# A change to a kernel

A Trainium2 kernel in raw Bass. Each change is traced through the code before it is run; then its result is given, and at the end why.

## The inputs

From the reference program:

~~~python
kernel_name = 'mk_gnn_resnorm_d4_gnn_r16_6ea98e'
~~~

The reference program's inputs, by name, type and shape:

~~~text
x: float32 [6250, 256]
src: int32 [100000]
dst: int32 [100000]
edge_weight: float32 [100000]
edge_weight1: float32 [100000, 1]
L0_gnn_W: float32 [512, 256]
L0_gnn_b: float32 [256]
L1_gnn_W1: float32 [256, 256]
L1_gnn_att_src1: float32 [4, 64]
L1_gnn_att_dst1: float32 [4, 64]
L1_gnn_b1: float32 [256]
L1_gnn_W2: float32 [256, 64]
L1_gnn_att_src2: float32 [1, 64]
L1_gnn_att_dst2: float32 [1, 64]
L1_gnn_b2: float32 [64]
L1_gnn_Wf: float32 [64, 256]
L1_gnn_bf: float32 [256]
L2_gnn_weight: float32 [256, 256]
L2_gnn_bias: float32 [256]
L3_gnn_W1: float32 [256, 256]
L3_gnn_b1: float32 [256]
L3_gnn_W2: float32 [256, 256]
L3_gnn_b2: float32 [256]
L3_gnn_W3: float32 [256, 256]
L3_gnn_b3: float32 [256]
L3_gnn_mw1: float32 [1, 8]
L3_gnn_mb1: float32 [8]
L3_gnn_mw2: float32 [8, 1]
L3_gnn_mb2: float32 [1]
~~~

## The kernel

This version passes the check below. Parts that the changes do not touch are left out, as marked.

~~~python
import itertools
import math
from collections import namedtuple
from contextlib import ExitStack, contextmanager
import numpy as np
import concourse.bass as bass
from concourse import mybir
P = 128
RING = 16
HALF = RING // 2
BUFS = 4
BATCH = 4
ONEHOTS = 8
AHEAD = 16
WITHIN = 2
COPIES = 4
# ... lines 17 to 34 left out
    blocks = 2 * math.ceil((nodes + P) / P / 2)
# ... lines 36 to 42 left out
    g.rows = math.ceil(g.nodes / P)
# ... lines 44 to 60 left out
def tiles_of(stack, nc):
    def sbuf(name, shape, dtype=FP32):
        return stack.enter_context(nc.sbuf_tensor(f"{name}_{nc.next_id()}", shape, dtype))
    def psum(name, shape=(P, 512), dtype=FP32):
        return stack.enter_context(nc.psum_tensor(f"{name}_{nc.next_id()}", list(shape), dtype))
    return sbuf, psum
def aggregate(nc, g, table, features, weights, heads, first_pass, softmax=False):
# ... lines 68 to 72 left out
    loops = g.tiles // RING
    with ExitStack() as stack:
        sbuf, psum = tiles_of(stack, nc)
        rows = sbuf("rows", [P, RING, table.shape[1]])
# ... lines 77 to 279 left out
def copy_sums(block, act, s, j, b, runs, zeros):
# ... lines 281 to 287 left out
    block.nc.scalar.copy(here, zeros).then_inc(s.cleared, 1)
class ScaledBlock:
    names = ("loaded", "own_loaded", "turned", "left_ready", "multiplied", "used", "finished", "stored")
# ... lines 291 to 294 left out
        self.own_rows, self.left = sbuf("own_rows", [P, g.features]), sbuf("left", [P, 2, P])
        self.biased, self.out = sbuf("biased", [P, g.features]), sbuf("out", [P, g.features])
        self.turned, self.product = psum("turned"), psum("product")
    def sync_start(self, sync, s):
        sync.dma_start(self.own_rows[:], self.own[0:P, :]).then_inc(s.own_loaded, 16)
        sync.dma_start(self.factor[:], by_rows(self.factor_dram)).then_inc(s.loaded, 16)
        sync.dma_start(self.bias[:], on_all(self.bias_dram)).then_inc(s.loaded, 16)
        sync.sem_inc(s.stored, 16)
    def sync(self, sync, s, j, b, following):
        if following is not None:
            sync.wait_ge(s.turned, j + 2)
            sync.dma_start(self.own_rows[:], self.own[nodes_of(following), :]).then_inc(s.own_loaded, 16)
# ... lines 307 to 313 stand in the diff
        pe.wait_ge(s.loaded, 32)
    def pe_first(self, pe, s, j, b, runs):
        matmul, identity = self.nc.tensor.matmul, self.g.identity[:]
        pe.wait_ge(s.own_loaded, j * 16 + 16)
        pe.wait_ge(s.added, runs)
        pe.wait_ge(s.left_ready, j + 1)
        for c in range(2):
            to = by_chunk(self.turned)[:, c, :]
            matmul(to, self.own_rows[:, c * P:(c + 1) * P], identity, start=c == 0, stop=False)
            done = matmul(to, identity, self.g.acc[:, c, nodes_of(b)], start=False, stop=c == 1)
        done.then_inc(s.turned, 1)
    def pe_second(self, pe, s, j, b):
# ... lines 326 to 334 left out
    def act_first(self, act, s, j, b, runs, zeros):
# ... lines 336 to 338 left out
        self.nc.scalar.copy(self.g.acc[:, :, nodes_of(b)], zeros).then_inc(s.cleared, 1)
    def act_second(self, act, s, j, b):
        act.wait_ge(s.used, j + 2)
        act.wait_ge(s.stored, j * 16 + 16)
# ... lines 343 to 356 left out
class WeightedBlock:
    names = ("loaded", "sums_ready", "multiplied", "used", "turned", "x_ready", "left_ready", "projected", "biased",
             "finished", "stored", "kept", *Normalised.names)
# ... lines 360 to 364 left out
        self.sums, self.left = sbuf("sums", [P, 2, P]), sbuf("left", [P, 2, P])
        self.biased_rows = sbuf("biased", [P, g.features])
        self.out = sbuf("out", [P, g.features])
        self.product, self.turned, self.projected = psum("product"), psum("turned"), psum("projected")
        self.normalised = Normalised(nc, g, sbuf)
    def sync_start(self, sync, s):
        for n, (tile, dram) in enumerate(zip((self.factor, self.bias, self.next_factor, self.next_bias), self.drams)):
            sync.dma_start(tile[:], on_all(dram) if n % 2 else by_rows(dram)).then_inc(s.loaded, 16)
        sync.sem_inc(s.stored, 16)
    def sync(self, sync, s, b, final=False):
        sync.wait_ge(s.x_ready, b + 2)
        sync.dma_start(self.keep[nodes_of(b), :], x_of(self.g, b)).then_inc(s.kept, 16)
# ... lines 377 to 384 stand in the diff
        pe.sem_inc(s.projected, 1)
        pe.wait_ge(s.loaded, 64)
    def pe_first(self, pe, s, b, runs):
        matmul, to = self.nc.tensor.matmul, self.product[:, 0:self.g.features]
        pe.wait_ge(s.used, b + 1)
        pe.wait_ge(s.sums_ready, b + 1)
        for c in range(2):
            matmul(to, self.sums[:, c, :], self.factor[:, c, :], start=c == 0, stop=False)
        matmul(to, self.g.identity[:], x_of(self.g, b), start=False, stop=True).then_inc(s.multiplied, 1)
    def pe_second(self, pe, s, b):
        pe.wait_ge(s.normal_ready, b + 1)
        pe.wait_ge(s.left_ready, b + 1)
# ... lines 397 to 412 left out
    def act_first(self, act, s, b, runs, zeros):
        copy_sums(self, act, s, b, b, runs, zeros)
        self.normalised.act(act, s, b)
    def act_second(self, act, s, b):
# ... lines 417 to 423 left out
        act.wait_ge(s.stored, b * 16 + 16)
# ... lines 425 to 446 left out
class LastBlock:
    names = ("own_loaded", "sums_ready", "multiplied", "used", "kept", *Normalised.names)
# ... lines 449 to 455 left out
    def sync_start(self, sync, s):
        sync.dma_start(self.own_rows[:], self.own[0:P, :]).then_inc(s.own_loaded, 16)
        sync.sem_inc(s.kept, 16)
    def sync(self, sync, s, j, b, following):
        if following is not None:
            sync.wait_ge(s.multiplied, j + 2)
            sync.dma_start(self.own_rows[:], self.own[nodes_of(following), :]).then_inc(s.own_loaded, 16)
        count = min(P, max(0, self.g.nodes - b * P))
        if count:
            sync.wait_ge(s.normal_ready, j + 1)
            sync.dma_start(self.output[nodes_of(b, count), :], self.normalised.normal[0:count, :]
                           ).then_inc(s.kept, 16)
    def sync_end(self, sync, s):
        sync.wait_ge(s.kept, 16 * (math.ceil(self.g.nodes / P) + 1))
# ... lines 470 to 484 left out
    def act_first(self, act, s, j, b, runs, zeros):
        copy_sums(self, act, s, j, b, runs, zeros)
# ... lines 487 to 491 left out
    def dve_first(self, dve, s, j, b):
        x = x_of(self.g, b)
        dve.wait_ge(s.kept, self.stores_before(j) * 16 + 16)
# ... lines 495 to 502 left out
def edge_pass(nc, g, table, weights, kind, **fields):
    loops, batches = g.tiles // RING, RING // BATCH
    with ExitStack() as stack:
        sbuf, psum = tiles_of(stack, nc)
        rows = sbuf("rows", [P, RING, g.features])
        onehots = sbuf("onehots", [P, AHEAD, P])
        index = sbuf("index", [P, RING], INT32)
        zeros = sbuf("zeros", [P, 2, P])
        banks = [psum(f"bank{h}") for h in range(2)]
        ends = kind(nc, g, sbuf, psum, **fields)
        gathered_names = [f"gathered{k}" for k in range(RING)]
        with phase(nc, "index_ready", "issued", "landed", "onehot_ready", "summed", "added", "cleared",
# ... lines 515 to 519 left out
                    for k in range(RING):
                        if k % HALF == 0:
                            pool.wait_ge(s.index_ready, i * 2 + (k // HALF + 1))
                        if k % BATCH == 0:
                            pool.wait_ge(s.summed, i * batches + (k // BATCH + 1))
                            pool.sem_inc(s.issued, 1)
                        nc.gpsimd.indirect_dma_start(
                            rows[:, k, :], None, table,
                            bass.IndirectOffsetOnAxis(ap=index[:, k:k + 1], axis=0),
                        ).then_inc(gathered[k], 16)
            @block.sync
            def _(sync):
# ... lines 532 to 539 stand in the diff
                def next_indices(i, half):
                    for k in range(half * HALF, (half + 1) * HALF):
                        act.wait_ge(gathered[k], i * 16 + 16)
                    act.sem_inc(s.landed, 1)
                    nc.scalar.copy(index[:, half * HALF:(half + 1) * HALF],
                                   g.source[:, bass.ds(i * RING + (RING + half * HALF), HALF)]
                                   ).then_inc(s.index_ready, 1)
                for half in range(2):
                    nc.scalar.copy(index[:, half * HALF:(half + 1) * HALF],
                                   g.source[:, half * HALF:(half + 1) * HALF]).then_inc(s.index_ready, 1)
                ends.act_start(act, s)
                act.wait_ge(s.cleared, 1)
                for i in range(WITHIN):
                    next_indices(i, 0)
                    next_indices(i, 1)
                with act.Fori(WITHIN, loops) as i:
                    ends.act_first(act, s, i - WITHIN, i * 2 + 2, zeros[:])
# ... lines 557 to 563 stand in the diff
            def _(pe):
                pe.sem_inc(s.summed, batches)
                def multiply(i, k):
                    h, first, final = k // HALF, k % HALF == 0, k % HALF == HALF - 1
                    if first:
                        pe.wait_ge(s.added, i * 2 + (h + 1))
                    pe.wait_ge(gathered[k], i * 16 + 16)
                    if k % BATCH == 0:
                        pe.wait_ge(s.onehot_ready, i * batches + (k // BATCH + 1))
                    for c in range(2):
                        done = nc.tensor.matmul(by_chunk(banks[h])[:, c, :], rows[:, k, c * P:(c + 1) * P],
                                                onehots[:, k, :], start=first and c == 0, stop=final and c == 1)
                    if k % BATCH == BATCH - 1:
                        done.then_inc(s.summed, 1)
                for i in range(WITHIN):
                    for k in range(RING):
                        multiply(i, k)
                ends.pe_start(pe, s)
                with pe.Fori(WITHIN, loops) as i:
                    for k in range(RING):
                        multiply(i, k)
                        if k == 3:
                            ends.pe_first(pe, s, i - WITHIN, i * 2 + 2)
                        if k == 9:
# ... lines 588 to 594 stand in the diff
            @block.vector
            def _(dve):
                def make(i, half):
                    for k in range(half * HALF, (half + 1) * HALF):
                        if k % BATCH == 0:
                            dve.wait_ge(s.summed, i * batches + (k // BATCH + 1))
                        tile = bass.ds(i * RING + k, 1)
                        made = nc.vector.tensor_scalar(onehots[:, k, :], g.iota[:], g.half_offset[:, tile],
                                                       weights[:, 0, tile], ALU.is_equal, ALU.mult)
                        if k % BATCH == BATCH - 1:
                            made.then_inc(s.onehot_ready, 1)
                def add(h, base, summed, before):
# ... lines 607 to 621 left out
                    if b is not None:
                        dve.wait_ge(s.cleared, b + 2)
                    add(0, base[1], i * batches + (batches + HALF // BATCH), i * 2 + 2)
                    if b is not None:
                        ends.dve_second(dve, s, b)
                nc.vector.memset(zeros[:], 0.0).then_inc(s.cleared, 1)
                nc.vector.memset(banks[1][:, 0:2 * P], 0.0).then_inc(s.added, 1)
                for i in range(WITHIN):
                    turn(i, bases(i))
                ends.dve_start(dve, s)
                with dve.Fori(WITHIN, loops) as i:
                    turn(i, bases(i), i - WITHIN)
# ... lines 634 to 645 stand in the diff
        free = lowest - 1
        gap = GROUP_TURNS // len(these)
        for at, b in enumerate(these):
            turns[n * GROUP_TURNS + 1 + at * gap].append(b)
    final = list(range(free, g.untouched - 1, -1))
    for at, b in enumerate(final):
        turns[g.turns - 1 - at].append(b)
    rest = list(range(g.turns - WITHIN, min(free + 1, g.untouched)))
    return turns, rest
def dense_pass(nc, g, table, weights, kind, **fields):
    loops, batches = g.turns, RING // BATCH
    steps_of_group = g.rows
# ... lines 658 to 680 left out
    with ExitStack() as stack:
        sbuf, psum = tiles_of(stack, nc)
        rows = sbuf("rows", [P, RING, g.features])
        onehots = sbuf("onehots", [P, AHEAD, P])
        index = sbuf("index", [P, RING], INT32)
        zeros = g.ahead[:].rearrange("p (c n) -> p c n", n=P)
# ... lines 687 to 691 left out
        ends = kind(nc, g, sbuf, psum, **fields)
        gathered_names = [f"gathered{k}" for k in range(RING)]
        with phase(nc, "index_ready", "issued", "landed", "onehot_ready", "summed", "added", "cleared",
# ... lines 695 to 739 left out
            def _(act):
# ... lines 741 to 747 left out
                def first(j, b, runs):
                    if group_of(b):
                        act.wait_ge(s.group_added, group_of(b))
                    ends.act_first(act, s, j, b, runs, zeros)
# ... lines 752 to 821 left out
            def _(dve):
# ... lines 823 to 850 left out
                nc.vector.memset(zeros, 0.0).then_inc(s.cleared, 1)
# ... lines 852 to 877 left out
class AttentionBlock:
# ... lines 879 to 954 left out
    def act_clear(self, act, s, b, zeros):
# ... lines 956 to 960 left out
        self.nc.scalar.copy(self.g.acc[0:self.lanes, 0:self.chunks, nodes_of(b)],
                            zeros[0:self.lanes, 0:self.chunks, :]).then_inc(s.cleared, 1)
# ... lines 963 to 1006 left out
                                     ).then_inc(s.divided, 1)
class FirstAttentionBlock(AttentionBlock):
    names = ("stored", *AttentionBlock.names)
    def __init__(self, nc, g, sbuf, psum, own, features, heads, feature_bias, factor, store):
        super().__init__(nc, g, sbuf, psum, own, features, heads, feature_bias, True)
        self.factor, self.store, self.columns = factor, store, store.shape[1]
        self.out = sbuf("out", [P, self.columns])
    def sync_begin(self, sync, s):
        self.sync_start(sync, s)
        sync.sem_inc(s.stored, 16)
    def sync_store(self, sync, s, b):
# ... lines 1018 to 1024 stand in the diff
        pe.wait_ge(s.used, b + 1)
        for c in range(self.chunks):
            done = self.nc.tensor.matmul(self.product[:, 0:self.columns], self.left[:, c, :],
                                         self.factor[:, c, 0:self.columns], start=c == 0,
                                         stop=c == self.chunks - 1)
        done.then_inc(s.multiplied, 1)
    def act_begin(self, act, s):
        self.act_start(act, s)
        act.sem_inc(s.used, 1)
        act.wait_ge(s.loaded, 16 * self.chunks)
    def act_late(self, act, s, b):
        act.wait_ge(s.multiplied, b + 2)
        act.wait_ge(s.stored, b * 16 + 16)
# ... lines 1038 to 1047 left out
class SecondAttentionBlock(AttentionBlock):
    names = ("kept", "x_ready", *AttentionBlock.names, *Normalised.names)
    def __init__(self, nc, g, sbuf, psum, own, features, heads, feature_bias, factor, bias, store):
        super().__init__(nc, g, sbuf, psum, own, features, heads, feature_bias, False)
        self.factor_dram, self.bias_dram, self.store = factor, bias, store
        self.factor, self.bias = sbuf("factor", [features, g.features]), sbuf("bias", [P, g.features])
        self.normalised = Normalised(nc, g, sbuf)
    def sync_begin(self, sync, s):
        self.sync_start(sync, s)
        sync.dma_start(self.factor[:], self.factor_dram).then_inc(s.loaded, 16)
        sync.dma_start(self.bias[:], on_all(self.bias_dram)).then_inc(s.loaded, 16)
        sync.sem_inc(s.kept, 16)
    def sync_store(self, sync, s, b):
# ... lines 1061 to 1067 stand in the diff
    def pe_third(self, pe, s, b):
        to = self.product[:, 0:self.g.features]
        pe.wait_ge(s.left_ready, b + 2)
        pe.wait_ge(s.used, b + 1)
        self.nc.tensor.matmul(to, self.left[:, 0, :], self.factor[:], start=True, stop=False)
        self.nc.tensor.matmul(to, self.g.identity[:], x_of(self.g, b), start=False, stop=True
                              ).then_inc(s.multiplied, 1)
    def act_begin(self, act, s):
        self.act_start(act, s)
        act.sem_inc(s.x_ready, 1)
        act.wait_ge(s.loaded, 48)
    def act_late(self, act, s, b):
# ... lines 1080 to 1088 left out
    def dve_late(self, dve, s, b):
        dve.wait_ge(s.x_ready, b + 1)
        dve.wait_ge(s.kept, b * 16 + 16)
# ... lines 1092 to 1100 left out
def attention_pass(nc, g, table, kind, inside, **fields):
    loops, batches, per_half = g.tiles // RING, RING // BATCH, HALF // BATCH
    with ExitStack() as stack:
        sbuf, psum = tiles_of(stack, nc)
        ends = kind(nc, g, sbuf, psum, own=table, **fields)
        features, heads, chunks, width = ends.features, ends.heads, ends.chunks, ends.width
        share, lanes, folded = features // heads, ends.lanes, ends.folded
        rows = sbuf("rows", [P, RING, table.shape[1]])
# ... lines 1109 to 1113 left out
        zeros = sbuf("zeros", [P, 2, P])
# ... lines 1115 to 1127 left out
        with phase(nc, "index_ready", "issued", "landed", "onehot_ready", "summed", "added", "cleared", "scaled",
# ... lines 1129 to 1147 left out
            def _(sync):
# ... lines 1149 to 1162 left out
                for n in range(2):
                    load_half(0, n)
                ends.sync_begin(sync, s)
                for n in range(2, 4):
                    load_half(0, n)
                for i in range(WITHIN + 1):
                    if i == WITHIN:
                        ends.sync_own(sync, s, 0)
                    load_half(i, 4)
                    load_half(i, 5)
                with sync.Fori(WITHIN + 1, loops - 1) as i:
                    ends.sync_own(sync, s, i - WITHIN)
# ... lines 1175 to 1185 stand in the diff
                def exponentials(i, batch):
                    act.wait_ge(s.exponent_ready, i * batches + (batch + 1))
                    nc.scalar.activation(weight_bank[:, batch, :, :], exponent[:, batch, :, :], ACT.Exp
                                         ).then_inc(s.weight_ready, 1)
                    kept = (rows[:, batch * BATCH:(batch + 1) * BATCH, features:features + 1] if folded
                            else edge_weight[:, batch, :, :])
                    nc.scalar.activation(kept, exponent[:, batch, :, :], ACT.Exp).then_inc(s.weight_kept, 1)
                    if batch % 2 == 1:
                        at = batch // 2 * HALF
                        nc.scalar.copy(index[:, at:at + HALF], g.source[:, bass.ds(i * RING + (RING + at), HALF)]
                                       ).then_inc(s.index_ready, 1)
                def turn(i, b=None, late=None):
# ... lines 1198 to 1204 left out
                    if b is not None:
                        ends.act_clear(act, s, b, zeros)
                    if late is not None:
                        ends.act_late(act, s, late)
                    exponentials(i, 3)
                    if late is not None:
                        ends.act_later(act, s, late)
                for half in range(2):
                    nc.scalar.copy(index[:, half * HALF:(half + 1) * HALF],
                                   g.source[:, half * HALF:(half + 1) * HALF]).then_inc(s.index_ready, 1)
                for i in range(WITHIN):
                    turn(i)
                ends.act_begin(act, s)
                act.wait_ge(s.cleared, 1)
# ... lines 1219 to 1231 stand in the diff
                pe.sem_inc(s.summed, batches)
                def shares(i, n):
                    if not inside:
                        return
                    h = n % 2
                    pe.wait_ge(s.from_window_ready, i * 2 + (n + 1))
                    pe.wait_ge(share_loaded[h], i * 16 + 16 * (n // 2 + 1))
                    if not (isinstance(i, int) and 2 * i + n < 2):
                        pe.wait_ge(s.exponent_ready, i * batches + (n - 1) * per_half)
                    for k in range(HALF):
                        done = nc.tensor.matmul(share_banks[h][:, k, :], from_window[:, h, k, :],
                                                window_share[:, h, :], start=True, stop=True)
# ... lines 1244 to 1264 left out
                        if k % HALF == BATCH - 1:
                            shares(i, k // HALF + 1)
                        if late is not None and k == 2:
                            ends.pe_third(pe, s, late)
                        if b is not None and k == 7:
                            ends.pe_first(pe, s, b, i * 2 + 2)
                        if b is not None and k == 13:
                            ends.pe_second(pe, s, b)
                shares(0, 0)
                for i in range(WITHIN):
                    turn(i)
                ends.pe_start(pe, s)
# ... lines 1277 to 1285 stand in the diff
            def _(dve):
                def exponents(i, batch):
                    slots = slice(batch * BATCH, (batch + 1) * BATCH)
                    for k in range(slots.start, slots.stop):
                        dve.wait_ge(gathered[k], i * 16 + 16)
                    if inside:
                        dve.wait_ge(s.shared, i * 2 + (batch // per_half + 1))
                        at = batch % per_half * BATCH
                        d = share_banks[batch // per_half][:, at:at + BATCH, :]
                    else:
                        d = g.alpha[:, 0:heads, bass.ds(i * RING + batch * BATCH, BATCH)].rearrange("p h i -> p i h")
                    to, rest = exponent[:, batch, :, :], bound[:]
# ... lines 1298 to 1358 left out
                nc.vector.memset(zeros[:], 0.0).then_inc(s.cleared, 1)
                for n in range(2):
                    turned_onehots(0, n)
                if not folded and inside:
                    nc.vector.memset(g.z, 0.0)
                nc.vector.memset(banks[1][:, 0:(chunks + 1) * P], 0.0).then_inc(s.added, 1)
                ends.dve_prepare(dve, s)
                for i in range(WITHIN):
                    turn(i)
                turn(WITHIN, 0)
                with dve.Fori(WITHIN + 1, loops) as i:
                    turn(i, i - WITHIN, i - (WITHIN + 1))
# ... lines 1371 to 1381 stand in the diff
        sbuf, psum = tiles_of(stack, nc)
        x_window = sbuf("x_window", [P, 2, g.features])
        source_row = sbuf("source_row", [P, 2, HALF, P], INT32)
        values = sbuf("values", [P, 2, HALF, 3])
        onehots = sbuf("onehots", [P, BUFS, P])
        same_source = sbuf("same_source", [P, BUFS, P])
        scrap = sbuf("scrap", [P, HALF, P])
        repeats = sbuf("repeats", [P, 2, HALF])
        moved = sbuf("moved", [P, 2, HALF])
        index = sbuf("index", [P, 2, HALF], INT32)
        cross = sbuf("cross", [P, BUFS, P])
        rows = sbuf("rows", [P, HALF, g.features])
# ... lines 1394 to 1404 left out
        with phase(nc, "kept", "x_loaded0", "x_loaded1", "row_loaded0", "row_loaded1", "own", "index_ready",
# ... lines 1406 to 1410 left out
            def _(pool):
                if first_pass:
                    pool.wait_ge(g.support_zeroed, 16 * 2 * HALF)
                for slot in range(HALF):
                    for part in range(2):
                        pool.dma_start(spare[slot, part], zeros[:, 0:P]).then_inc(scattered[slot], 16)
# ... lines 1417 to 1431 left out
                        ).then_inc(scattered[k % HALF], 16)
                for slot in range(HALF):
                    pool.wait_ge(scattered[slot], 16 * (g.tiles // HALF + 2))
                pool.wait_ge(s.index_ready, g.tiles // HALF + 1)
            @block.sync
            def _(sync):
                later, fifth = [], g.blocks // 5
                if first_pass:
                    x_rows = g.x_dram.rearrange("(b p) f -> p b f", p=P)
                    later += [(g.x[:, b:b + fifth, :], x_rows[:, b:b + fifth, :]) for b in range(0, g.blocks, fifth)]
                    for n, dram in scratch.items():
                        target = dram.rearrange("(p i) v -> p (i v)", p=P)
                        for at in range(0, g.tiles * n, zeros.shape[1]):
                            to = min(at + zeros.shape[1], g.tiles * n)
                            later.append((target[:, at:to], zeros[:, 0:to - at]))
                    later += [(g.half_offset_dram[:], g.half_offset[:]),
                              (g.half_base_float_dram[:], g.half_base_float[:])]
                def tail(i):
                    if not first_pass:
                        return
                    sync.wait_ge(s.tail_used, i + 1)
                    sync.dma_start(tail_row[:], g.key_row[0:1, bass.ds(i * (TAIL_BATCH * P), width)]
                                   .to_broadcast([P, width])).then_inc(s.tail_loaded, 16)
                matrix_steps = g.matrix.rearrange("(i q p n) a -> p i q (n a)", i=g.tiles // RING, p=P, n=GROUP)
                def zero(i, q):
                    if first_pass:
                        sync.dma_start(matrix_steps[:, bass.ds(i, 1), q, :].rearrange("p i n -> p (i n)"),
                                       zeros[:, 0:GROUP]).then_inc(g.matrix_zeroed, 16)
                def loads(i):
                    tail(i)
# ... lines 1462 to 1473 left out
                for i, (out, in_) in enumerate(later):
                    loads(i)
                    sync.dma_start(out, in_).then_inc(s.kept, 16)
                with sync.Fori(len(later), g.tiles // RING) as i:
                    loads(i)
                if later:
                    sync.wait_ge(s.kept, 16 * len(later))
# ... lines 1481 to 1642 left out
def write_matrix(nc, g, pool, first, count):
    for n in range(first, first + count):
        at = g.turns * RING - g.tail + n
        nc.gpsimd.indirect_dma_start(
            g.matrix, bass.IndirectOffsetOnAxis(ap=g.matrix_index[:, at:at + 1], axis=0),
            g.matrix_value[:, at:at + 1], None,
            bounds_check=g.matrix.shape[0] - 1, oob_is_err=False).then_inc(g.matrix_written, 16)
# ... lines 1650 to 1697 left out
def set_up(nc, g, t, support, zeros):
    with ExitStack() as stack:
# ... lines 1700 to 1719 left out
        tail_dst, later = sbuf("tail_dst", [P, tail_tiles]), sbuf("later", [P, tail_tiles])
# ... lines 1721 to 1726 left out
        hid = t.L3_gnn_mw2.shape[0]
        with phase(nc, "loaded", "iota", "own", "relu", "added", "gated", "kept",
                   "turned", "wide", "zeros_ready", "keyed", "keys_kept") as (block, s):
            @block.sync
            def _(sync):
                for out, dram in ((g.source[:, 0:g.tiles], t.src_tile),
# ... lines 1733 to 1738 left out
                    sync.dma_start(out, dram).then_inc(s.loaded, 16)
                for at, param in ((0, t.L3_gnn_mw1), (hid, t.L3_gnn_mb1), (2 * hid, t.L3_gnn_mw2),
                                  (3 * hid, t.L3_gnn_mb2)):
                    n = hid if at < 3 * hid else 1
                    sync.dma_start(mlp[:, at:at + n], param.rearrange("a b -> (a b)").unsqueeze(0).to_broadcast([P, n])
                                   if len(param.shape) == 2 else param.unsqueeze(0).to_broadcast([P, n])
                                   ).then_inc(s.loaded, 16)
                sync.wait_ge(s.keyed, 1)
                lead = no_key.shape[1]
# ... lines 1748 to 1754 left out
                sync.dma_start(row[g.key_row.shape[1] - P:].unsqueeze(0), no_key[:, 0:P]).then_inc(s.keys_kept, 16)
# ... lines 1756 to 1761 left out
            def _(act):
                act.wait_ge(s.loaded, 16 * 12)
                act.wait_ge(s.zeros_ready, 1)
                for n in range(COPIES):
                    flat = support[n].rearrange("n f -> (n f)")
                    size = flat.shape[0] // parts
                    for part in range(parts):
                        target = flat[part * size:(part + 1) * size].rearrange("(p z) -> p z", p=P)
                        act.dma_start(target, zeros).then_inc(g.support_zeroed, 16)
# ... lines 1771 to 1782 left out
            def _(pe):
                pe.wait_ge(s.kept, 1)
# ... lines 1785 to 1790 left out
            def _(dve):
                link = linker(dve, s.own)
                nc.vector.memset(zeros, 0.0).then_inc(s.zeros_ready, 1)
# ... lines 1794 to 1831 left out
                for n in range(1, GROUPS):
                    link(nc.vector.tensor_scalar(later[:], tail_dst[:], g.nodes - n * GROUP - 0.5,
                                                 float((g.rows * P + 1) * GROUP), ALU.is_lt, ALU.mult))
                    link(nc.vector.tensor_tensor(entry, entry, later[:], ALU.add))
                link(nc.vector.tensor_scalar(later[:], tail_dst[:], g.nodes - 0.5, SKIPPED, ALU.is_gt, ALU.mult))
# ... lines 1837 to 1845 left out
                nc.vector.scalar_tensor_tensor(entry, later[:], outside[:, 0:1], entry, ALU.add, ALU.add)
# ... lines 1847 to 1853 left out
                nc.vector.tensor_reduce(small[:, 2:3], g.reset[:], AXX, ALU.min).then_inc(s.kept, 1)
# ... lines 1855 to 1886 left out
        after, totals = psum("after")[:, 0:g.blocks], psum("totals")[:, 0:g.blocks]
# ... lines 1888 to 1936 left out
        ends = sbuf("ends", [P, columns])
# ... lines 1938 to 1967 left out
        rows = sbuf("rows", [P, RING, heads])
# ... lines 1969 to 1997 left out
def store_edges(nc, g, pairs):
    with phase(nc, "stored") as (block, s):
        @block.sync
        def _(sync):
            for dram, tile in pairs:
                sync.dma_start(dram, tile, allow_slow_non_contiguous=True).then_inc(s.stored, 16)
            sync.wait_ge(s.stored, 16 * len(pairs))
# ... lines 2005 to 2220 left out
def lay_out_weights(nc, g, exponents, inverse, spare, heads, planes):
    rows = max(r for r in range(1, P + 1) if g.tiles % r == 0)
# ... lines 2223 to 2225 left out
    with ExitStack() as stack:
# ... lines 2227 to 2229 left out
        with phase(nc, "product", "stored", "loaded", "turned", "copied") as (block, s):
            jobs = [(h, n) for h in range(heads) for n in range(groups)]
            @block.sync
            def _(sync):
                sync.wait_ge(s.product, 1)
                for h in range(heads):
                    sync.dma_start(planes[h].rearrange("(p i) -> p i", p=P), product[:, h, :]).then_inc(s.stored, 16)
                sync.wait_ge(s.stored, 16 * heads)
# ... lines 2238 to 2264 left out
def combine(nc, g, spec):
# ... lines 2266 to 2279 left out
    with ExitStack() as stack:
# ... lines 2281 to 2305 left out
        with phase(nc, "issued", "product_used", "added", "loaded0", "loaded1", "scaled", "copied", "turned", "summed", "left_ready",
                   "pairs_added", "selector_zeroed", "selector_ready", "own_added", "support_summed", "support_turned", "multiplied", "finished", "out_free",
                   "stored0", "stored1") as (block, s):
            loaded, stored = [s.loaded0, s.loaded1], [s.stored0, s.stored1]
# ... lines 2310 to 2326 left out
            if not residual:
                @block.gpsimd
                def _(pool):
                    pool.sem_inc(s.out_free, body)
                    with pool.Fori(0, g.blocks // body) as i:
                        for h in range(2):
# ... lines 2333 to 2336 left out
                            ).then_inc(stored[h], 16)
                        for h in range(2):
                            pool.wait_ge(stored[h], i * 16 + 16)
# ... lines 2340 to 2463 left out
            def _(dve):
# ... lines 2465 to 2503 left out
                def use_product(i, j):
# ... lines 2505 to 2510 left out
                    if spec.finish in ("relu", "add"):
                        first = nc.vector.tensor_tensor(to, got, spec.bias[:], ALU.add)
                    elif spec.finish == "weight_sum":
                        first = nc.vector.scalar_tensor_tensor(to, spec.bias[:], g.weight_sum[:, blk(i, j)],
                                                               got, ALU.mult, ALU.add)
                    elif spec.finish == "last":
                        first = nc.vector.tensor_tensor(to, got, rows[:, j, :], ALU.add)
                    elif spec.finish == "scale":
                        first = nc.vector.scalar_tensor_tensor(to, got, g.root_degree[:, blk(i, j)],
# ... lines 2520 to 2560 left out
def project(nc, g, spec):
# ... lines 2562 to 2572 left out
    with ExitStack() as stack:
# ... lines 2574 to 2584 left out
        with phase(nc, "own", "variance_ready", "root_ready", "normed", "kept", "turned", "left_ready",
                   "multiplied", "biased", "finished", "out_free", "stored0", "stored1") as (block, s):
            stored = [s.stored0, s.stored1]
# ... lines 2588 to 2592 left out
            def _(sync):
                if not product_of:
                    for n, (dram, tile, b) in enumerate(spec.norm_stores):
                        sync.wait_ge(s.normed, b)
                        sync.dma_start(dram, tile).then_inc(stored[0], 16)
                    sync.wait_ge(stored[0], 16 * len(spec.norm_stores))
                    return
                sync.sem_inc(s.out_free, body)
                with sync.Fori(0, g.blocks // body) as i:
                    for h in range(2):
                        sync.wait_ge(s.finished, i * body + ((h + 1) * group + depth))
                        sync.dma_start(
                            spec.store[nodes(i, h * group, group), :].rearrange("(b p) f -> p b f", p=P),
                            out[:, h * group:(h + 1) * group, 0:spec.stored_columns]).then_inc(stored[h], 16)
                    for h in range(2):
                        sync.wait_ge(stored[h], i * 16 + 16)
                        sync.sem_inc(s.out_free, group)
            @block.scalar
            def _(act):
# ... lines 2612 to 2616 left out
                act.sem_inc(s.kept, depth)
                def keep(i, j):
                    act.wait_ge(s.normed, i * body + (j + 1))
                    nc.scalar.copy(g.x[:, blk(i, j), :].rearrange("p a f -> p (a f)"), normal[:, j % depth, :]
                                   ).then_inc(s.kept, 1)
# ... lines 2622 to 2659 left out
            def _(dve):
# ... lines 2661 to 2674 left out
                def normalise(i, j):
                    x = g.x[:, blk(i, j), :].rearrange("p a f -> p (a f)")
                    if product_of:
                        dve.wait_ge(s.kept, i * body + (j + 1))
# ... lines 2679 to 2704 left out
def load(nc, *pairs):
    with phase(nc, "loaded") as (block, s):
        @block.sync
        def _(sync):
            for tile, dram in pairs:
                sync.dma_start(tile, dram, allow_slow_non_contiguous=True).then_inc(s.loaded, 16)
            sync.wait_ge(s.loaded, 16 * len(pairs))
def by_rows(weight):
    return weight.rearrange("(c p) n -> p c n", p=min(P, weight.shape[0]))
def on_all(bias):
    return bias.unsqueeze(0).to_broadcast([P, bias.shape[0]])
def load_weights(nc, pairs, factors):
    with ExitStack() as stack:
        sbuf, _ = tiles_of(stack, nc)
        widest = max(weight.shape[1] for _, weight, _, _ in factors)
        att = sbuf("att", [P, len(factors), 2, widest])
        each = sbuf("each", [P, 2, 2, widest])
        with phase(nc, "own", "loaded") as (block, s):
            @block.sync
            def _(sync):
                for f, (factor, weight, att_src, att_dst) in enumerate(factors):
                    n = weight.shape[1]
# ... lines 2727 to 2730 left out
                for tile, dram in pairs:
                    sync.dma_start(tile, dram).then_inc(s.loaded, 16)
                sync.wait_ge(s.loaded, 16 * (3 * len(factors) + len(pairs)))
            @block.vector
            def _(dve):
                link = linker(dve, s.own)
                dve.wait_ge(s.loaded, 16 * (3 * len(factors) + len(pairs)))
                for f, (factor, weight, att_src, att_dst) in enumerate(factors):
                    heads, n = att_src.shape[0], weight.shape[1]
# ... lines 2740 to 2750 left out
def build_program(nc, t, output):
    nodes, features, edges = t.nodes, t.x.shape[1], t.edges
    tiles, blocks = sizes(nodes, edges)
    g = Graph()
    g.nodes, g.edges, g.features, g.tiles, g.blocks = nodes, edges, features, tiles, blocks
    dense_sizes(g)
    padded, slots = blocks * P, tiles * P
    heads, hidden = t.L1_gnn_att_src1.shape
    def dram(name, shape):
        return nc.dram_tensor(name, shape, FP32, kind="Internal").ap()
    g.half_offset_dram = dram("half_offset_dram", [P, tiles])
    g.half_base_float_dram = dram("half_base_float_dram", [1, tiles // HALF])
    g.source_flat, g.dst_flat, g.x_dram = t.src_flat, t.dst_flat, t.x
    g.key_row = dram("key_row", [1, (tiles - g.tail + 2) * P])
    support = [dram(f"support{n}", [padded + P, features]) for n in range(COPIES)]
    spare = dram("spare", [HALF, 2, P, P])
    rows1, rows2 = dram("gat_rows1", [padded, features + 2 * heads]), dram("gat_rows2", [padded, hidden + 2])
    logits1, logits2 = dram("gat_logits1", [padded, heads]), dram("gat_logits2", [padded, 1])
    norm1, norm2, norm3 = (dram(f"norm{n}", [padded, features]) for n in (1, 2, 3))
    gcn = [dram(f"gcn_rows{n}", [padded, features]) for n in range(3)]
    scratch = {n: dram(f"scratch{n}", [slots, n]) for n in (2 * heads, heads, 2, 1)}
    segment = {n: dram(f"segment{n}", [slots, n]) for n in (heads, 1)}
    planes = dram("planes", [heads, slots])
    g.matrix = dram("matrix", [GROUPS * g.rows * P * GROUP, 1])
    with ExitStack() as stack:
        sbuf, _ = tiles_of(stack, nc)
        g.source = sbuf("source", [P, tiles + RING], INT32)
        g.source_chunk = sbuf("source_chunk", [P, tiles + RING], INT32)
        g.edge_values = sbuf("edge_values", [P, tiles, 3])
        g.half_base = sbuf("half_base", [1, tiles // HALF + 3], INT32)
        g.window_lane = sbuf("window_lane", [P, tiles // HALF + 2])
        g.half_base_float = sbuf("half_base_float", [1, tiles // HALF])
        g.half_last_window = sbuf("half_last_window", [1, 1], INT32)
        g.half_offset = sbuf("half_offset", [P, tiles])
# ... lines 2785 to 2833 left out
        with inner:
            top, bottom = part("top", [P, 2, features]), part("bottom", [P, 2, features])
            bias = part("bias", [P, features])
            with ExitStack() as first:
                zeros = tiles_of(first, nc)[0]("zeros", [P, (blocks + 1) * features * COPIES // (2 * HALF)])
                set_up(nc, g, t, support, zeros[:])
# ... lines 2840 to 2844 left out
                windows(nc, g, lambda first: scatter_by_source(nc, g, support, spare, scratch, zeros[:], histogram,
# ... lines 2846 to 2873 left out
        with ExitStack():
            factor = factor2
            def first_again():
                inner, part = scoped()
                with inner:
                    bias = part("bias", [P, 2])
                    load(nc, *((bias[:, c:c + 1], t.L1_gnn_b1[c * P:(c + 1) * P].unsqueeze(1)) for c in range(2)))
                    combine(nc, g, spec(own=rows1, heads=heads, factor=[factor], feature_bias=bias, rectify=True,
                                        columns=hidden + 2, store=rows2, stored_columns=hidden + 2, logits_at=hidden,
                                        finish="logits"))
            attend(nc, g, rows1, logits1, features, heads, segment[heads], scratch, planes, FirstAttentionBlock,
                   False, clear_sums, first_again, lambda: None, feature_bias=t.L1_gnn_b1, factor=factor, store=rows2)
        load(nc, (g.x[0:heads], by_block(norm1)[0:heads]))
        g.z = g.acc[0:1, 1, :]
        norm_store = [(by_block(norm2)[:, b:min(b + 10, blocks), :],
                       g.x[:, b:min(b + 10, blocks), :], min(b + 10, blocks)) for b in range(0, blocks, 10)]
        def second_again():
            inner, part = scoped()
            with inner:
# ... lines 2893 to 2896 left out
                combine(nc, g, spec(own=rows2, features=hidden, heads=1, factor=[factor], feature_bias=feature_bias,
                                    bias=bias, finish="add"))
            project(nc, g, spec(finish="norm", norm_stores=norm_store))
        attend(nc, g, rows2, logits2, hidden, 1, segment[1], scratch, planes, SecondAttentionBlock, True,
               None, second_again,
               lambda: load(nc, (g.x[:], by_block(norm1))), feature_bias=t.L1_gnn_b2, factor=t.L1_gnn_Wf,
               bias=t.L1_gnn_bf, store=norm2)
# ... lines 2904 to 2908 left out
        def weighted_again():
            inner, part = scoped()
            with inner:
# ... lines 2912 to 2915 left out
                project(nc, g, spec(factor=factor, bias=bias, store=gcn[0], finish="scale"))
            store_edges(nc, g, [(by_block(norm3), g.x[:])])
        def scaled_again(n, weight, bias_dram):
            inner, part = scoped()
            with inner:
                factor, bias = part("factor", [P, 2, features]), part("bias", [P, features])
                load(nc, (factor[:], by_rows(weight)), (bias[:], on_all(bias_dram)))
                combine(nc, g, spec(own=gcn[n], factor=[factor], bias=bias, rectify=True, store=gcn[n + 1],
                                    finish="scale"))
        def last_again():
            combine(nc, g, spec(own=gcn[2], finish="last"))
            project(nc, g, spec(finish="norm", norm_stores=out_stores))
        edge_pass(nc, g, norm2, edge_weight, WeightedBlock, factor=t.L2_gnn_weight, bias=t.L2_gnn_bias,
                  keep=norm3, next_factor=t.L3_gnn_W1, next_bias=t.L3_gnn_b1, store=gcn[0])
        again_if_uneven(nc, g, norm2, edge_weight, lambda: load(nc, (g.x[:], by_block(norm2))), weighted_again)
        for n, (w, b) in enumerate(((t.L3_gnn_W2, t.L3_gnn_b2), (t.L3_gnn_W3, t.L3_gnn_b3))):
            dense_pass(nc, g, gcn[n], gate, ScaledBlock, own=gcn[n], factor=w, bias=b, store=gcn[n + 1])
            again_if_uneven(nc, g, gcn[n], gate, lambda: None, lambda n=n, w=w, b=b: scaled_again(n, w, b))
        dense_pass(nc, g, gcn[2], gate, LastBlock, own=gcn[2], output=output)
        again_if_uneven(nc, g, gcn[2], gate, lambda: load(nc, (g.x[:], by_block(norm3))), last_again)
# ... lines 2936 to 2939 left out
def lay_out(inputs):
    nodes, edges = inputs["x"].shape[0], inputs["src"].shape[0]
    tiles, blocks = sizes(nodes, edges)
    g = Graph()
    g.nodes, g.edges, g.tiles, g.blocks = nodes, edges, tiles, blocks
# ... lines 2945 to 2953 left out
    before = np.concatenate([np.full(1, -1, dst.dtype), dst[:-1]])
    arrays = {n: np.ascontiguousarray(inputs[n]) for n in _PLAIN}
    x = np.zeros((blocks * P, inputs["x"].shape[1]), np.float32)
# ... lines 2957 to 2963 left out
def kernel(**inputs):
# ... lines 2965 to 2968 left out
    t = {n: nc.dram_tensor(f"in_{n}", a.shape, mybir.dt.from_np(a.dtype), kind="ExternalInput").ap()
         for n, a in arrays.items()}
    t.update(nodes=inputs["x"].shape[0], edges=inputs["src"].shape[0])
    output = nc.dram_tensor("out", inputs["x"].shape, FP32, kind="ExternalOutput").ap()
# ... lines 2973 to 2975 left out
~~~

## The check

Each version is built for the chip and then run in the instruction-level simulator with its race detector on. The run must end, and the outputs must be finite and agree with the reference within bounds. A version can fail by a data race, a semaphore race, a deadlock, NaN or inf, wrong values, a read of memory that it has not written, or a refusal by the build. The simulator fills memory that was never written with NaN and refuses most reads of bytes that still belong to an earlier tile.

## Change 1, to the kernel above

~~~diff
--- before.py
+++ after.py
@@ -307,7 +307,7 @@
         sync.wait_ge(s.finished, j + 2)
         sync.dma_start(self.store[nodes_of(b), :], self.out[:]).then_inc(s.stored, 16)
     def sync_end(self, sync, s):
-        sync.wait_ge(s.stored, 16 * (self.g.blocks + 1))
+        sync.wait_ge(s.stored, 16 * (self.g.rows + 1))
     def pe_start(self, pe, s):
         pe.sem_inc(s.turned, 1)
         pe.sem_inc(s.multiplied, 1)
@@ -377,8 +377,8 @@
         sync.wait_ge(s.finished, b + 2)
         sync.dma_start(self.store[nodes_of(b), :], self.out[:]).then_inc(s.stored, 16)
     def sync_end(self, sync, s):
-        sync.wait_ge(s.stored, 16 * (self.g.blocks + 1))
-        sync.wait_ge(s.kept, 16 * self.g.blocks)
+        sync.wait_ge(s.stored, 16 * (self.g.rows + 1))
+        sync.wait_ge(s.kept, 16 * self.g.rows)
     def pe_start(self, pe, s):
         pe.sem_inc(s.multiplied, 1)
         pe.sem_inc(s.turned, 1)
@@ -532,8 +532,8 @@
                 ends.sync_start(sync, s)
                 with sync.Fori(0, loops - WITHIN) as b:
                     ends.sync(sync, s, b)
-                for b in range(loops - WITHIN, g.blocks):
-                    ends.sync(sync, s, b, b == g.blocks - 1)
+                for b in range(loops - WITHIN, g.rows):
+                    ends.sync(sync, s, b, b == g.rows - 1)
                 ends.sync_end(sync, s)
             @block.scalar
             def _(act):
@@ -557,7 +557,7 @@
                     next_indices(i, 0)
                     next_indices(i, 1)
                     ends.act_second(act, s, i - WITHIN)
-                for b in range(loops - WITHIN, g.blocks):
+                for b in range(loops - WITHIN, g.rows):
                     ends.act_first(act, s, b, 2 * loops + 2, zeros[:])
                     ends.act_second(act, s, b)
             @block.tensor
@@ -588,7 +588,7 @@
                             ends.pe_second(pe, s, i - WITHIN)
                         if k == 13:
                             ends.pe_third(pe, s, i - WITHIN)
-                for b in range(loops - WITHIN, g.blocks):
+                for b in range(loops - WITHIN, g.rows):
                     ends.pe_first(pe, s, b, 2 * loops + 2)
                     ends.pe_second(pe, s, b)
                     ends.pe_third(pe, s, b)
@@ -634,12 +634,12 @@
                 final = dve.value_load(g.half_base[0:1, g.tiles // HALF:g.tiles // HALF + 1], min_val=0,
                                        max_val=(g.blocks - 1) * P)
                 add(1, final, g.tiles // BATCH + batches, 2 * loops + 1)
-                for b in range(loops - WITHIN, g.blocks):
+                for b in range(loops - WITHIN, g.rows):
                     ends.dve_first(dve, s, b)
                     ends.dve_second(dve, s, b)
 def ends_by_turn(g):
     turns = {t: [t - WITHIN] for t in range(WITHIN, g.turns)}
-    free, taken = g.blocks - 1, []
+    free, taken = g.rows - 1, []
     for n in range(1, GROUPS):
         lowest = math.ceil((g.nodes - n * GROUP) / P)
         these = list(range(free, lowest - 1, -1))
@@ -1018,7 +1018,7 @@
         sync.wait_ge(s.used, b + 2)
         sync.dma_start(self.store[nodes_of(b), :], self.out[:]).then_inc(s.stored, 16)
     def sync_end(self, sync, s):
-        sync.wait_ge(s.stored, 16 * (self.g.blocks + 1))
+        sync.wait_ge(s.stored, 16 * (self.g.rows + 1))
         sync.wait_ge(s.loaded, 16 * self.chunks)
     def pe_third(self, pe, s, b):
         pe.wait_ge(s.left_ready, b + 2)
@@ -1061,7 +1061,7 @@
         sync.wait_ge(s.normal_ready, b + 1)
         sync.dma_start(self.store[nodes_of(b), :], self.normalised.normal[:]).then_inc(s.kept, 16)
     def sync_end(self, sync, s):
-        sync.wait_ge(s.kept, 16 * (self.g.blocks + 1))
+        sync.wait_ge(s.kept, 16 * (self.g.rows + 1))
     def pe_start(self, pe, s):
         super().pe_start(pe, s)
         pe.wait_ge(s.loaded, 48)
@@ -1175,11 +1175,11 @@
                     load_half(i, 4)
                     load_half(i, 5)
                     ends.sync_store(sync, s, i - (WITHIN + 1))
-                for b in range(loops - 1 - WITHIN, g.blocks):
-                    if b < g.blocks - 1:
+                for b in range(loops - 1 - WITHIN, g.rows):
+                    if b < g.rows - 1:
                         ends.sync_own(sync, s, b)
                     ends.sync_store(sync, s, b - 1)
-                ends.sync_store(sync, s, g.blocks - 1)
+                ends.sync_store(sync, s, g.rows - 1)
                 ends.sync_end(sync, s)
             @block.scalar
             def _(act):
@@ -1219,13 +1219,13 @@
                 turn(WITHIN, 0)
                 with act.Fori(WITHIN + 1, loops) as i:
                     turn(i, i - WITHIN, i - (WITHIN + 1))
-                for b in range(loops - WITHIN, g.blocks + 1):
-                    if b < g.blocks:
+                for b in range(loops - WITHIN, g.rows + 1):
+                    if b < g.rows:
                         ends.act_own(act, s, b)
                     ends.act_left(act, s, b - 1)
                     ends.act_late(act, s, b - 1)
                     ends.act_later(act, s, b - 1)
-                    if b < g.blocks:
+                    if b < g.rows:
                         ends.act_clear(act, s, b, zeros)
             @block.tensor
             def _(pe):
@@ -1277,9 +1277,9 @@
                 turn(WITHIN, 0)
                 with pe.Fori(WITHIN + 1, loops) as i:
                     turn(i, i - WITHIN, i - (WITHIN + 1))
-                for b in range(loops - WITHIN, g.blocks + 1):
+                for b in range(loops - WITHIN, g.rows + 1):
                     ends.pe_third(pe, s, b - 1)
-                    if b < g.blocks:
+                    if b < g.rows:
                         ends.pe_first(pe, s, b, 2 * loops + 2)
                         ends.pe_second(pe, s, b)
             @block.vector
@@ -1371,11 +1371,11 @@
                 final = dve.value_load(g.half_base[0:1, g.tiles // HALF:g.tiles // HALF + 1], min_val=0,
                                        max_val=(g.blocks - 1) * P)
                 add(1, final, g.tiles // BATCH + batches, 2 * loops + 1)
-                for b in range(loops - WITHIN, g.blocks + 1):
+                for b in range(loops - WITHIN, g.rows + 1):
                     ends.dve_divide(dve, s, b - 1)
                     ends.dve_late(dve, s, b - 1)
                     ends.dve_later(dve, s, b - 1)
-                    if b < g.blocks:
+                    if b < g.rows:
                         ends.dve_invert(dve, s, b)
 def scatter_by_source(nc, g, support, spare, scratch, zeros, histogram, first_pass):
     with ExitStack() as stack:
~~~

### Trace

1. The diff in order.
   - ScaledBlock.sync_end: the `stored` target goes from blocks+1 to rows+1 units of 16.
   - WeightedBlock.sync_end: same for `stored`; `kept` goes from 16*blocks to 16*rows.
   - edge_pass sync, act, pe and dve tails: `range(loops - WITHIN, g.rows)`; touches `g.x`, `g.acc`, `norm3`, `gcn[0]`.
   - ends_by_turn: `free = g.rows - 1`; the dense block schedule.
   - First/SecondAttentionBlock.sync_end: rows+1 for `stored` (rows2) and `kept` (norm2).
   - attention_pass sync, act, pe and dve tails: rows in place of blocks; touches `g.acc`, `own_rows`, `rows2`, `norm2`, `g.x`.

2. Sizes. `g.rows = math.ceil(g.nodes / P)` and `blocks = 2 * math.ceil((nodes + P) / P / 2)`. For an example of 10000 nodes, rows = 79 and blocks = 2*ceil(39.56) = 80. In general blocks >= rows + 1, because (nodes+P)/P is one block more. So one or two blocks at the end are dropped: in the example block 79, DRAM rows 10112..10239.

3. ScaledBlock count. `sync.sem_inc(s.stored, 16)` seeds 16 and each `sync` stores once. 79 blocks give 16 + 79*16 = 1280 = 16*(79+1). The wait can be met exactly, provided the schedule has exactly rows blocks.

4. WeightedBlock count. `stored` has a seed, so 16*(rows+1). `kept` has no seed in sync_start, one store per block, so 16*rows. Both meet their totals.

5. edge_pass tails. With an example of 79 loops, the Fori covers b = 0..76 and the tails cover 77 and 78. Sync, act, pe and dve all use the same range, so the per-block increments and waits on `x_ready`, `left_ready`, `used` and `finished` stay paired. The flag `b == g.rows - 1` marks the new last block. A mismatch would arise only if loops - WITHIN exceeded rows, and the code keeps loops near rows.

6. ends_by_turn. Does it cover each block once? Turns take 0..g.turns-WITHIN-1; groups take `range(free, lowest - 1, -1)` starting now at rows-1; `final` and `rest` take what lies between. Could `these` be empty and `GROUP_TURNS // len(these)` divide by zero? For GROUP at least P, lowest = ceil((nodes - GROUP)/P) <= rows - 1, so one or more blocks stay. GROUP's definition is left out. The gap grows with a shorter list, but as `GROUP_TURNS // len(these)` it keeps `at * gap` below `GROUP_TURNS`, so positions stay within the group's turns.

7. LastBlock. `sync.wait_ge(s.kept, 16 * (math.ceil(self.g.nodes / P) + 1))` already counts rows, and `if count:` skips empty blocks. `stores_before` is left out; its dependence on the schedule cannot be judged.

8. attention sync tail. Range 76..78: `sync_own` for 76 and 77, `sync_store` for 75, 76 and 77, then `ends.sync_store(sync, s, g.rows - 1)` stores 78. With the loop's stores 0..74 that makes 79, so `stored` reaches 16*80. Act: b = 77, 78, 79, with own/clear skipped at 79 and late for 76, 77, 78. PE: third for 76..78, first/second for 77 and 78. DVE: divide for 76..78, invert for 77 and 78. The handshakes balance.

9. Clears of `g.acc`. Block 79 is no longer cleared. `add` may still touch its columns, since `max_val=(g.blocks - 1) * P` admits bases up to 10112. Nobody finishes that block now, so stale sums there stay unread by the block ends. A finite leftover does no harm.

10. Which DRAM rows lose their only writer? `rows2`, `norm2`, `norm3` and `gcn` rows from rows*P upward. The other writers printed are inside `first_again` and its siblings, which run from the fallback passed to `attend` or `again_if_uneven`. On the ordinary path the tail of `rows2` therefore stays as allocated: kind="Internal", never written.

11. Who reads those rows? Indirect gathers use `g.source`; its padding values are left out. The dense pass uses `steps_of_group = g.rows`, so it stops at rows. The unconditional `load(nc, (g.x[0:heads], by_block(norm1)[0:heads]))` reads norm1, which these block ends do not write. `load(nc, (g.x[:], by_block(norm2)))` sits in a lambda of the fallback.

12. The second attention pass is called with `inside` True and table rows2. There `shares` does `matmul(share_banks[h][:, k, :], from_window[:, h, k, :], window_share[:, h, :], start=True, stop=True)`, guarded by `share_loaded`. So P rows of a window, one per partition, are contracted with a one-hot. `window_share` comes by `load_half`, whose body is left out; its name and `own=table` point to the destination logits in rows2, at the window of a half's base.

13. Can a window pass row rows*P? Bases are not block aligned: `add` takes a loaded value up to (blocks-1)*P, and blocks is sized from nodes + P so that a window starting at any node fits. Padding edges carry destinations at or above nodes: `tensor_scalar(later[:], tail_dst[:], g.nodes - 0.5, SKIPPED, ALU.is_gt, ALU.mult)` picks them out. A padding half with base 10000 spans rows 10000..10127, of which 10112..10127 are in block 79. In a real last half any base above 9984 crosses as well.

14. Effect. Before the change, FirstAttentionBlock stored block 79 of rows2 with finite values. Now those rows hold NaN from the fill. In the contraction a one-hot zero meets NaN on the window lane, and 0*NaN is NaN, so every edge of the half gets a NaN share. It continues through `exponents` and `ACT.Exp` to the weights. Does the one-hot mask it later? A NaN weight spoils all columns of its one-hot product, so the bank gets NaN too. A clamp through `half_last_window` could keep the window lower, but its lines are left out.

15. Weighing. The semaphore totals and paired tails close, so deadlock is not expected; no new pair of unordered accesses appears. The fault met first would be the second attention pass reading window rows of rows2 that lost their only ordinary writer, showing as NaN in the shares matmul or its exponent. A direct report of an unwritten read is the alternative. What remains uncertain is the unseen load and base clamp. Forecast: NaN on the way.

Verdict before the run: it produces NaN or inf (chance of passing: 42 in 100).

### Result

The version produced NaN or inf.

~~~text
NonfiniteError: gat_rows2 has 62 nan elements, 48.4375%
~~~

## Trying a fix

Steps 10 and 14 found it: `gat_rows2` lost its writer past `rows * P`. 62 of 128 elements likely means a one-column window starting 66 rows below that edge. A repair can supply finite tail rows; `sync_end` of `FirstAttentionBlock` can do so without recomputing blocks.

~~~diff
--- before.py
+++ after.py
@@ -1011,4 +1011,5 @@
         super().__init__(nc, g, sbuf, psum, own, features, heads, feature_bias, True)
         self.factor, self.store, self.columns = factor, store, store.shape[1]
+        self.tail_from = own[g.rows * P:g.blocks * P, 0:self.columns]
         self.out = sbuf("out", [P, self.columns])
     def sync_begin(self, sync, s):
@@ -1021,4 +1022,6 @@
         sync.wait_ge(s.stored, 16 * (self.g.rows + 1))
         sync.wait_ge(s.loaded, 16 * self.chunks)
+        sync.dma_start(self.store[self.g.rows * P:self.g.blocks * P, :], self.tail_from).then_inc(s.stored, 16)
+        sync.wait_ge(s.stored, 16 * (self.g.rows + 2))
     def pe_third(self, pe, s, b):
         pe.wait_ge(s.left_ready, b + 2)
~~~

The copy fills every dropped row of `rows2` from the same rows of `rows1`, which the version before the change likely read as own rows. It starts after all counted stores, so `stored` stays exact and ends at rows+2 units. One-hot zeros then meet finite values. The risks are a source tail or column span that is not as assumed, and a later fault in the left-out dense schedule that the NaN hid. Chance of passing: 73 in 100.

The patched version passed the check.

The pass confirms that defined rows past `rows * P` in `rows2` end the failure; the patched version was not run on a chip. The patch cures that fault and keeps the shorter tails, giving up one serial copy and wait in `sync_end`. That those `rows1` rows are written was a guess at left-out lines. The copied values are finite stand-ins, not second-layer results. No real edge has its destination past `rows * P`, and how padding edges are masked stands in left-out lines. `norm2`, `norm3` and `gcn` keep unstored tails; `load(nc, (g.x[:], by_block(norm2)))` in the fallback may read one.

## Why change 1 failed

The rule is the check's: memory that was never written is NaN. Before the change `ends.sync_store(sync, s, g.blocks - 1)` in `attention_pass` kept these rows defined, since it stored the last padded block too, so a window could cross `g.rows * P` and still read defined rows.

On a chip the rows would hold leftover bytes. Finite ones might vanish under zero one-hot entries; NaN bits would not. This was not run.

The trace in hindsight. The forecast of NaN was right, and by the right cause. Steps 10 to 13 decided it: `rows2` lost its ordinary writer, and a window may cross `rows*P`.

Step 15 put first a NaN "showing as NaN in the shares matmul or its exponent" and kept a direct report as the alternative. The message names the DRAM tensor itself, so the path of step 14 through `ACT.Exp` was not what the run reported.

The counts in steps 2, 3, 4 and 8 recompute for the assumed 10000 nodes and 79 loops. Step 12 rested on the left-out body of `load_half`, and step 13's padding base was an example. The patched version passes with the same tails, so the semaphore totals and the uncleared `g.acc` block cause no failure in the simulator.

To carry over. When a change stops a pass from storing its last padded blocks, list every later read of those DRAM tensors, including unaligned windows that can straddle the new end, and name who still writes the rows beyond it.
